# A change to a kernel

A Trainium2 kernel in raw Bass for eight cores. Each change is traced through the code before it is run; then its result is given, and at the end why.

## The inputs

From the reference program:

~~~python
kernel_name = 'mk_sandwich_d1_jaxref_1024_8283ee'
def setup_inputs(seed: int = 0):
    np.random.seed(seed)
    _w = jnp.asarray
    def _L0_attn_setup():
        import jax, jax.numpy as jnp
        import numpy as np
        D_MODEL = 1024
        N_HEADS = 16
        HEAD_DIM = 64
        WINDOW = 512
        ROPE_BASE = 10000.0
        def _rope_tables(L, hd, dtype):
            inv_freq = 1.0 / ROPE_BASE ** (jnp.arange(0, hd, 2, dtype=jnp.float32) / hd)
            freqs = jnp.arange(L, dtype=jnp.float32)[:, None] * inv_freq[None, :]
            cos = jnp.repeat(jnp.cos(freqs), 2, axis=-1).astype(dtype)
            sin = jnp.repeat(jnp.sin(freqs), 2, axis=-1).astype(dtype)
            return (cos, sin)
        def _rotate_half(x):
            x1 = x[..., ::2]
            x2 = x[..., 1::2]
            return jnp.stack((-x2, x1), axis=-1).reshape(x.shape)
        key = jax.random.key(seed)
        k1, k2, k3 = jax.random.split(key, 3)
        x = jax.random.normal(k1, (1, 4096, D_MODEL), jnp.float32)
        w_qkv = jax.random.normal(k2, (D_MODEL, 3 * D_MODEL), jnp.float32) * 0.02
        w_out = jax.random.normal(k3, (D_MODEL, D_MODEL), jnp.float32) * 0.02
        return {'x': x, 'w_qkv': w_qkv, 'w_out': w_out}
    _L0_attn_in = _L0_attn_setup()
    def _L0_ffn_setup():
        import jax, jax.numpy as jnp
        import numpy as np
        DIM = 1024
        def _reference_tuple_inner(x, W_r, W_k, W_v, mu_r, mu_k):
            B, T, C = x.shape
            x_prev = jnp.concatenate([jnp.zeros((B, 1, C), x.dtype), x[:, :-1, :]], axis=1)
            xr = mu_r * x + (1.0 - mu_r) * x_prev
            xk = mu_k * x + (1.0 - mu_k) * x_prev
            r = jax.nn.sigmoid(jnp.einsum('btc,dc->btd', xr, W_r))
            k = jnp.einsum('btc,dc->btd', xk, W_k)
            k_act = jnp.square(jax.nn.relu(k))
            out = r * jnp.einsum('btc,dc->btd', k_act, W_v)
            new_state = x[:, -1, :]
            return (out, new_state)
        key = jax.random.key(seed)
        ks = jax.random.split(key, 6)
        B, T, C = (8, 2048, DIM)
        x = jax.random.normal(ks[0], (B, T, C), dtype=jnp.float32)
        s = 1.0 / np.sqrt(C)
        W_r = jax.random.uniform(ks[1], (C, C), jnp.float32, -s, s)
        W_k = jax.random.uniform(ks[2], (C, C), jnp.float32, -s, s)
        W_v = jax.random.uniform(ks[3], (C, C), jnp.float32, -s, s)
        mu_r = jax.random.uniform(ks[4], (C,), jnp.float32)
        mu_k = jax.random.uniform(ks[5], (C,), jnp.float32)
        return {'x': x, 'W_r': W_r, 'W_k': W_k, 'W_v': W_v, 'mu_r': mu_r, 'mu_k': mu_k}
    _L0_ffn_in = _L0_ffn_setup()
    _d = {
        "L0_attn_x": _L0_attn_in["x"],
        "L0_attn_w_qkv": _L0_attn_in["w_qkv"],
        "L0_attn_w_out": _L0_attn_in["w_out"],
        "L0_ffn_W_r": _L0_ffn_in["W_r"],
        "L0_ffn_W_k": _L0_ffn_in["W_k"],
        "L0_ffn_W_v": _L0_ffn_in["W_v"],
        "L0_ffn_mu_r": _L0_ffn_in["mu_r"],
        "L0_ffn_mu_k": _L0_ffn_in["mu_k"],
    }
    _x0 = _d["L0_attn_x"]
    _d["L0_attn_x"] = jax.random.normal(jax.random.fold_in(jax.random.key(seed), 1), (4, 4096, 1024), dtype=_x0.dtype)
    del _x0
    return _d
~~~

## The kernel

This version passes the check below. Parts that the changes do not touch are left out, as marked.

~~~python
import numpy as np
import ml_dtypes
import concourse.bass as bass
import concourse.mybir as mybir
from concourse.bass_utils import run_bass_kernel_spmd
from contextlib import ExitStack
F32 = mybir.dt.float32
BF16 = mybir.dt.bfloat16
AF = mybir.ActivationFunctionType
ALU = mybir.AluOpType
AX = mybir.AxisListType
bfloat16 = ml_dtypes.bfloat16
D = 1024
NH = 16
HD = 64
EXT = 2560
NT = 20
QT0 = 3
NQ = NT - QT0
OUT_T = 2048
MASKV = -1e30
EPS = 1e-5
R = 6
XR = 5
RV = 6
PR = 4
TS = 16
LATE = 18
SEMS = (
# ... lines 30 to 37 left out
MM_SLOT = {"x": -2, "k0": 1, "k1": 2, "q0": 3, "kt": 5, "q1": 6, "v0": 8, "qt": 9, "v1": 11, "ot": 40,
           "w0": 44, "w1": 47}
STEP_SLOT = {"xload": -17, "tabload": -21, "stats1": -8, "rstd1": -7, "norm1": -6, "stats2a": 46,
             "stats2b": 48, "rstd2": 48, "nb2": 49, "apply2": 51, "add2": 52, "spill": 54}
HEAD_SLOT = {
# ... lines 43 to 51 left out
        "k0": 41, "k1": 42, "kt": 56, "q0": 45, "q1": 46, "qt": 58},
}
KG = 27
QG = 37
V0_SLOT = {"0": 59, "1": 60, "2": 62, "3": 64}
S_OFF = 12
EX_LAG = 2
PT_LAG = 3
AV_LAG = 9
OEV_LAG = 10
FK0 = 316
FK0_STEP = 2
FR0 = 334
F1 = 349
UNITS = [("fk", 0), ("fk", 1), ("fk", 2), ("fk", 3), ("fk", 4), ("fk", 5), ("fk", 6), ("fk", 7), ("fr", 0), ("fr", 1),
         ("fr", 2), ("fr", 3), ("fv", 0), ("fv", 1), ("fr", 4), ("fr", 5), ("fv", 2), ("fv", 3), ("fr", 6),
         ("fr", 7), ("fv", 4), ("fv", 5), ("fv", 6), ("fv", 7)]
EARLY_SLOT = {"stats3": 54, "rstd3": 56, "norm3": 58, "tx": 60}
MASK_OFF = 7
ITEM0 = {1: 320, 2: 345, 3: 369}
ITEM_STEP = {1: 3, 2: 2, 3: 3}
ITEM_SLOT = {"ld": -6, "stats3": -1, "rstd3": -1, "norm3": 1, "tx": 3}
MIX_START = {1: 337, 2: 358, 3: 382}
MIX_STEP = {1: 3, 2: 3, 3: 3}
DIF0 = 182
DIF_STEP = 16
POOL_STEP = 3
DIF_LEAD = 3
RMIX_LAG = 3
SMIX_LAG = 1
OUT_LAG = {"ff": 2, "rstd4": 2, "nb4": 3, "t2": 3, "ob": 5, "store": 12, "res": 0}
WF_SLOT = {"wfk": 305, "wfr": 316, "wfv": 327}
WF_STEP = 2
CAST0 = 80
CAST_STEP = 8
FULL_SLOT = 334
SPLIT = 640
HEAD_END = 59
N_FIRST = -30
def slot_table():
    table = {}
    for t in range(NT):
        steps = {} if t < QT0 else {w: TS * t + off for w, off in {**MM_SLOT, **STEP_SLOT}.items()}
        steps.update(HEAD_SLOT.get(t, {}))
        if t < 3:
            steps.update({"k0": KG + t, "k1": KG + t})
        elif t == 3:
            steps.update({"q0": QG, "q1": QG})
        if t == 0:
            steps.update({"v0": V0_SLOT["3"], "v1": V0_SLOT["3"]})
        for what, n in steps.items():
            assert (what, n) not in table
            table[(what, n)] = t
    for t in range(4, 8):
        table[("mask", TS * t + MASK_OFF)] = t
    for i in range(5):
        for what, off in EARLY_SLOT.items():
            table[(what, TS * (QT0 + i) + off)] = i
    for i in range(5, 17):
        sup, o = divmod(i - 1, 4)
        for what, off in ITEM_SLOT.items():
            table[(what, ITEM0[sup] + ITEM_STEP[sup] * o + off)] = i
    for c in range(8):
        for sup in range(1, 4):
            n = MIX_START[sup] + MIX_STEP[sup] * c // 2
            table[("mix", n)] = 8 * sup + c
            table[("dif", n - DIF_LEAD)] = 8 * sup + c
            table[("rmix", n + RMIX_LAG)] = 8 * sup + c
            table[("smix", n + SMIX_LAG)] = 8 * sup + c
        table[("dif", DIF0 + DIF_STEP * c)] = c
        for step in range(4):
            table[("pmix", DIF0 + DIF_STEP * c + POOL_STEP * (step + 1))] = 4 * c + step
    for sup in range(4):
        for i, (kind, j) in enumerate(UNITS):
            if sup > 0:
                n = F1 + 24 * (sup - 1) + i
            else:
                n = FK0 + FK0_STEP * i if i < 8 else FR0 + i - 8
            table[(kind, n)] = 8 * sup + j
            if kind == "fv":
                table[("ff", n + OUT_LAG["ff"])] = 8 * sup + j
                if j % 2 == 1:
                    for what in ("rstd4", "nb4", "t2", "ob", "store", "res"):
                        table[(what, n + OUT_LAG[what])] = 4 * sup + j // 2
    for what, n in WF_SLOT.items():
        for c in range(4):
            table[(what, n + WF_STEP * c)] = c
    for c in range(4):
        table[("vc", V0_SLOT[str(c)])] = c
    for i in range(24):
        table[("cast", CAST0 + CAST_STEP * i)] = i
    return table
AT = slot_table()
N_LAST = max(max(n for what, n in AT), TS * (NT - 1) + S_OFF + 15 + max(AV_LAG, OEV_LAG)) + 1
def tile_at(n, what):
    return AT.get((what, n))
HEAD_USES = {}
MM_ORDER = ("x", "k0", "k1", "q0", "kt", "q1", "vc", "v0", "qt", "v1", "ot", "w0", "w1", "tx", "fk", "fr", "fv")
def mm_units():
    table, uses, open_uses, count = {}, {}, {}, 0
    HEAD_USES.clear()
    for n in range(N_FIRST, N_LAST):
        for kind in MM_ORDER:
            t = tile_at(n, kind)
            if t is not None:
# ... lines 157 to 164 left out
                    table[(kind, t)] = (len(table), bank, open_uses[bank])
                    continue
                if n < HEAD_END:
                    bank = (6, 7, 0, 1, 2, 3, 4, 5)[count % (6 if open_uses else 8)]
                    HEAD_USES[bank] = uses.get(bank, 0) + 1
                elif n < FULL_SLOT:
                    bank = 6 + count % 2
                else:
                    bank = (6, 7, 0, 1, 2, 3)[count % 6]
                table[(kind, t)] = (len(table), bank, uses.get(bank, 0))
                uses[bank] = uses.get(bank, 0) + 1
                count += 1
    return table
MMI = mm_units()
def rope_units():
    table = {}
    for n in range(N_FIRST, N_LAST):
        for i, kind in enumerate(("k0", "k1", "q0", "q1")):
            t = tile_at(n, kind)
            if t is not None:
                table[(t, i)] = len(table)
    return table
ROPE = rope_units()
def mm_no(kind, t):
    return MMI[(kind, t)][0] + 1
def pair_no(t, p):
    return (t - QT0) * 8 + p
def head_at(n, lag):
    t, h = divmod(n - lag - S_OFF, TS)
    return (t, h) if QT0 <= t < NT else None
def head_no(t, h):
    return (t - QT0) * 16 + h
def group_no(t, g):
    return (t - QT0) * 2 + g
def rope_no(t, i):
    return ROPE[(t, i)]
def build_nc():
    nc = bass.Bass("TRN2", target_bir_lowering=False)
    d_x = nc.dram_tensor("x_ext", [EXT, D], F32, kind="ExternalInput").ap()
    d_wqkv = nc.dram_tensor("wqkv", [D, 3 * D], F32, kind="ExternalInput").ap()
    d_wout = nc.dram_tensor("wout", [D, D], F32, kind="ExternalInput").ap()
    d_wr = nc.dram_tensor("wr", [D, D], F32, kind="ExternalInput").ap()
    d_wk = nc.dram_tensor("wk", [D, D], F32, kind="ExternalInput").ap()
    d_wv = nc.dram_tensor("wv", [D, D], F32, kind="ExternalInput").ap()
    d_tabs = nc.dram_tensor("tabs", [128, EXT], F32, kind="ExternalInput").ap()
    d_mus = nc.dram_tensor("mus", [128, 16], F32, kind="ExternalInput").ap()
    d_consts = nc.dram_tensor("consts", [128, 8], F32, kind="ExternalInput").ap()
    d_ident = nc.dram_tensor("ident", [128, 128], BF16, kind="ExternalInput").ap()
    d_mq = nc.dram_tensor("mq", [128, 5 * 640], BF16, kind="ExternalInput").ap()
    d_out = nc.dram_tensor("out", [OUT_T, D], F32, kind="ExternalOutput").ap()
    d_wff = nc.dram_tensor("wff", [3, D, D], BF16, kind="Internal").ap()
    d_spill = nc.dram_tensor("x2spill", [NQ * 128, D], F32, kind="Internal").ap()
    es = ExitStack()
    S = {n: es.enter_context(nc.semaphore(n)) for n in SEMS}
# ... lines 219 to 225 left out
    with es:
        consts = es.enter_context(nc.sbuf_tensor("sb_consts", [128, 8], F32))
        mus = es.enter_context(nc.sbuf_tensor("sb_mus", [128, 16], F32))
        ident = es.enter_context(nc.sbuf_tensor("sb_ident", [128, 128], BF16))
        wbig = es.enter_context(nc.sbuf_tensor("wbig", [128, 24 * 1024], BF16))
        CE = consts[:, 2:3]
        CH = consts[:, 3:4]
        def wslice(base, c, lo, n):
            return wbig[:, base * 8192 + c * 1024 + lo:base * 8192 + c * 1024 + lo + n]
        with ExitStack() as p1:
            def sb(name, shape, dt):
                return p1.enter_context(nc.sbuf_tensor(name, shape, dt))
# ... lines 238 to 251 left out
            PT = sb("PT", [128, PR * 1280], BF16)
            onat = sb("onat", [128, 1024], BF16)
# ... lines 254 to 257 left out
            rs = sb("rs", [128, 32], F32)
            rl = sb("rl", [128, 16], F32)
# ... lines 260 to 263 left out
            PS = p1.enter_context(nc.psum_tensor("PS", [128, 4096], F32))
# ... lines 265 to 285 left out
            def mm_col(kind, t):
                return MMI[(kind, t)][1] * 512
            def empty_sem(kind, t):
                return S["free%d" % MMI[(kind, t)][1]]
            def empty_cnt(kind, t):
                return MMI[(kind, t)][2] + 1
            def wait_bank(pe, kind, t):
                bank, uses = MMI[(kind, t)][1:]
                if uses > 0:
                    pe.wait_ge(S["free%d" % bank], uses)
                if bank < 4 and uses == HEAD_USES.get(bank, 0):
                    pe.wait_ge(S["mx"], NQ * 16)
            def wait_head(pe, bank):
                if HEAD_USES.get(bank, 0) > 0:
                    pe.wait_ge(S["free%d" % bank], HEAD_USES[bank])
            def xsem(t):
                return S[("x0", "x1", "x2r", "x3", "x4")[t % XR]]
            def ptsem(pr):
                return S["pt%d" % (pr % PR)]
            def tabsem(t):
                return S["tab%d" % (t % 4)]
            def spsem(t):
                return S["spA"] if t % 2 == 0 else S["spB"]
            def odd_even_cnt(t, first):
                return 16 * ((t - first) // 2 + 1)
            def x_tile(t):
                return xb[:, (t % XR) * 1024:(t % XR) * 1024 + 1024]
            def xlt_part(t, lo, n):
                if t < 2:
                    return t1h[:, t * 1024 + lo:t * 1024 + lo + n]
                if t < 4:
                    return (onat if t == 2 else oTs)[:, lo:lo + n]
                return xlt[:, (t % 2) * 1024 + lo:(t % 2) * 1024 + lo + n]
            def stat(tab, t, k, n):
                return tab[:, (t % 2) * 16 + k:(t % 2) * 16 + k + n]
            def s_pieces(t, base):
                pieces = []
                for kb in range(5):
                    if t == QT0 and kb == 0:
                        continue
                    col = base + kb * 128
                    slot = (t - 4 + kb) % R
                    if pieces:
                        kb0, col0, n0 = pieces[-1]
                        if col0 // 512 == col // 512 and (t - 4 + kb0) % R + n0 == slot:
                            pieces[-1] = (kb0, col0, n0 + 1)
                            continue
                    pieces.append((kb, col, 1))
                return pieces
            def x2_tile(i):
                if i < 5:
                    return x_tile(i + QT0)
                if i < 9:
                    home = (tmpAB, tmpAB, xb, xb)[i - 5]
                    j = (i - 5) % 2
                else:
                    j = (i - 9) % 3 - 1
                    home = xb if j < 0 else tmpAB
                    j = 2 if j < 0 else j
                return home[:, j * 1024:(j + 1) * 1024]
            def xl2_part(i, lo, n):
                if i < 5:
                    return xl2a[:, lo:lo + n]
                return kqnat[:, (i % 2) * 1024 + lo:(i % 2) * 1024 + lo + n]
            def res_tile(g):
                return (kTf if g % 6 < 3 else vf)[:, (g % 3) * 1024:(g % 3) * 1024 + 1024]
            def stat2(tab, i, k, n):
                return tab[:, (i % 2) * 16 + k:(i % 2) * 16 + k + n]
            def spilled(eng, i):
                eng.wait_ge(spsem(i + QT0), odd_even_cnt(i + QT0, QT0))
# ... lines 356 to 412 left out
                    i = tile_at(n, "ld")
# ... lines 414 to 427 left out
                    g = tile_at(n, "res")
# ... lines 429 to 438 left out
                    g = tile_at(n, "store")
# ... lines 440 to 453 left out
            def transposes(pe, kind, t, src, base):
                col = 2 * mm_col(kind, t)
                for c in range(8):
                    last = pe.transpose(PSb[:, col + c * 128:col + (c + 1) * 128],
                                        src[:, base + c * 128:base + (c + 1) * 128], ident[:])
                last.then_inc(S["mm"], 1)
            def product(pe, kind, t, base, lo):
                col = mm_col(kind, t)
                for c in range(8):
                    last = pe.matmul(PSf[:, col:col + 512], xlt_part(t, c * 128, 128),
                                     wslice(base, c, lo, 512), start=(c == 0), stop=(c == 7))
                last.then_inc(S["mm"], 1)
            def inputs(pe, t):
                wait_bank(pe, "x", t)
                pe.wait_ge(S["xln"], t + 1)
                transposes(pe, "x", t, xln, (t % 2) * 1024)
            def partial(pe, kind, t, base, lo, cc):
                col = mm_col(kind, t)
                for c in (2 * cc, 2 * cc + 1):
                    last = pe.matmul(PSf[:, col:col + 512], xlt_part(t, c * 128, 128),
                                     wslice(base, c, lo, 512), start=(c == 0), stop=(c == 7))
                if cc == 3:
                    last.then_inc(S["mm"], 1)
            def head_keys(pe):
                for cc in range(4):
                    pe.wait_ge(S["wk%d" % cc], 16)
                    for t in range(3):
                        if cc == 0:
                            wait_bank(pe, "k0", t)
                            wait_bank(pe, "k1", t)
                            pe.wait_ge(empty_sem("x", t), empty_cnt("x", t))
                        partial(pe, "k0", t, 1, 0, cc)
                        partial(pe, "k1", t, 1, 512, cc)
                    if cc == 1:
                        inputs(pe, 3)
            def head_queries(pe):
                for cc in range(4):
                    pe.wait_ge(S["wq%d" % cc], 16)
                    if cc == 0:
                        wait_bank(pe, "q0", QT0)
                        wait_bank(pe, "q1", QT0)
                    partial(pe, "q0", QT0, 0, 0, cc)
                    partial(pe, "q1", QT0, 0, 512, cc)
            def head_values(pe, cc):
                pe.wait_ge(S["wv%d" % cc], 16)
                if cc == 0:
                    wait_bank(pe, "v0", 0)
                    wait_bank(pe, "v1", 0)
                partial(pe, "v0", 0, 2, 0, cc)
                partial(pe, "v1", 0, 2, 512, cc)
            def scores(pe, t, h):
                no = head_no(t, h)
                if h == 0:
                    pe.wait_ge(empty_sem("kt", t), empty_cnt("kt", t))
                    pe.wait_ge(empty_sem("qt", t), empty_cnt("qt", t))
                if no >= 2:
                    pe.wait_ge(S["mx"], no - 1)
                p, odd = divmod(h, 2)
                if no < 2:
                    wait_head(pe, 2 * odd)
                    wait_head(pe, 2 * odd + 1)
                qq = qO if odd else qE
                qc = (t % 2) * 1024 + p * 128
                for kb, col, nb in s_pieces(t, odd * 1024):
                    kc = (p * R + (t - 4 + kb) % R) * 128
                    last = pe.matmul(PSf[:, col:col + nb * 128], qq[:, qc:qc + 128],
                                     kT[:, kc:kc + nb * 128], start=True, stop=True)
                last.then_inc(S["sc"], 1)
            def weighted(pe, t, p):
                pr = pair_no(t, p)
                g = p // 4
                first_kb = 1 if t == QT0 else 0
                pe.wait_ge(ptsem(pr), 16 * (pr // PR + 1))
                if p == 0:
                    pe.wait_ge(empty_sem("v1", t), empty_cnt("v1", t))
                if p % 4 == 0 and group_no(t, g) < 2:
                    wait_head(pe, 4 + g)
                if p % 4 == 0 and group_no(t, g) >= 2:
                    pe.wait_ge(S["oev"], group_no(t, g) - 1)
                for odd in range(2):
                    h = 2 * p + odd
                    col = 2048 + g * 512 + (h % 8) * 64
                    for kb in range(first_kb, 5):
                        pc = (pr % PR) * 1280 + (odd * 5 + kb) * 128
                        vc = ((t - 4 + kb) % RV) * 1024 + h * 64
                        last = pe.matmul(PSf[:, col:col + 64], PT[:, pc:pc + 128], v_nat[:, vc:vc + 64],
                                         start=(kb == first_kb), stop=(kb == 4))
                last.then_inc(S["av"], 1)
            def tensor_program(pe):
                pe.wait_ge(S["setup"], 48)
                for n in range(N_FIRST, N_LAST):
# ... lines 545 to 589 left out
                    t = tile_at(n, "v1")
                    if t is not None and t > 0:
                        wait_bank(pe, "v1", t)
                        product(pe, "v1", t, 2, 512)
                    t = tile_at(n, "ot")
                    if t is not None:
                        wait_bank(pe, "ot", t)
                        pe.wait_ge(S["oev"], group_no(t, 1) + 1)
                        transposes(pe, "ot", t, onat, 0)
                    for h, kind in enumerate(("w0", "w1")):
                        t = tile_at(n, kind)
                        if t is not None:
                            if t == QT0:
                                pe.wait_ge(S["wo"], 64)
                            wait_bank(pe, kind, t)
                            pe.wait_ge(empty_sem("ot", t), empty_cnt("ot", t))
                            col = mm_col(kind, t)
                            for c in range(8):
                                last = pe.matmul(PSf[:, col:col + 512], oTs[:, c * 128:(c + 1) * 128],
                                                 wout_b[:, c * 1024 + h * 512:c * 1024 + h * 512 + 512],
                                                 start=(c == 0), stop=(c == 7))
                            last.then_inc(S["mm"], 1)
                    at = head_at(n, 0)
                    if at is not None:
                        scores(pe, *at)
                    at = head_at(n, AV_LAG)
                    if at is not None and at[1] % 2 == 1:
                        weighted(pe, at[0], at[1] // 2)
                    i = tile_at(n, "tx")
                    if i is not None:
                        wait_bank(pe, "tx", i)
                        pe.wait_ge(S["xl2"], i + 1)
                        col = 2 * mm_col("tx", i)
                        for c in range(8):
                            last = pe.transpose(PSb[:, col + c * 128:col + (c + 1) * 128], xl2_part(i, c * 128, 128),
                                                ident[:])
                        last.then_inc(S["mm"], 1)
                    u = tile_at(n, "fk")
                    if u is not None:
                        sup, j = divmod(u, 8)
                        if u == 0:
                            pe.wait_ge(S["wfk"], 64)
                        if u == 0:
                            pe.wait_ge(S["mix0"], 32)
# ... lines 634 to 637 left out
                        for c in range(8):
                            last = pe.matmul(PSf[:, col:col + 512], wslice(1, c, j * 128, 128),
                                             xk_home[sup][:, c * 512:c * 512 + 512], start=(c == 0), stop=(c == 7))
                        last.then_inc(S["mm"], 1)
                    u = tile_at(n, "fr")
                    if u is not None:
                        sup, j = divmod(u, 8)
                        o, h = divmod(j, 2)
                        if u == 0:
                            pe.wait_ge(S["wfr"], 64)
                        elif j == 0:
                            pe.wait_ge(S["mixr"], 8 * sup)
# ... lines 650 to 657 left out
                    if u is not None:
# ... lines 659 to 666 left out
                        for c in range(8):
                            last = pe.matmul(PSf[:, col:col + 512], kaT[:, c * 512 + o * 128:c * 512 + o * 128 + 128],
                                             wslice(2, c, h * 512, 512), start=(c == 0), stop=(c == 7))
                        last.then_inc(S["mm"], 1)
            def rope(ve, kind, t, i):
                no = rope_no(t, i)
# ... lines 673 to 675 left out
                if no >= 2:
                    ve.wait_ge(S["nat"], no - 1)
                ve.wait_ge(S["mm"], mm_no(kind, t))
                ve.tensor_tensor(bass.AP(tmpAB, toff, [[2048, 128], [64, 8], [32, 2], [1, 32]]),
                                 bass.AP(PS, base, [[4096, 128], [64, 8], [32, 2], [1, 32]]),
                                 bass.AP(tabs, tb, [[512, 128], [0, 8], [0, 2], [1, 32]]), ALU.mult)
                ve.tensor_tensor(bass.AP(tmpAB, 1024 + toff, [[2048, 128], [64, 8], [32, 2], [1, 32]]),
                                 bass.AP(PS, base + 32, [[4096, 128], [64, 8], [-32, 2], [1, 32]]),
                                 bass.AP(tabs, tb + 64, [[512, 128], [0, 8], [32, 2], [1, 32]]),
                                 ALU.mult).then_inc(empty_sem(kind, t), 1)
            def row_max(ve, t, h):
                no = head_no(t, h)
                lo = 128 if t == QT0 else 0
                mcol = (1 + t % 2 if 4 <= t <= 7 else 0) * 640
                ve.wait_ge(S["sc"], no + 1)
                if no == 0:
                    ve.wait_ge(S["masks"], 16)
                if 4 <= t <= 7 and h == 0:
                    ve.wait_ge(S["mask%d" % (t % 2)], 16 * (t // 2 - 1))
                if no >= 4:
                    ve.wait_ge(S["ex"], no - 3)
                col = (h % 2) * 1024
                dst = (no % 4) * 640
                ve.tensor_tensor_reduce(out=sneg[:, dst + lo:dst + 640], in0=PSf[:, col + lo:col + 640],
                                        in1=mqs[:, mcol + lo:mcol + 640], scale=-0.125, scalar=3e38,
                                        op0=ALU.add, op1=ALU.min,
                                        accum_out=nm[:, (t % 2) * 16 + h:(t % 2) * 16 + h + 1]).then_inc(S["mx"], 1)
            def stats3(ve, i):
                if i < 5:
                    ve.wait_ge(S["x2"], i + 1)
                else:
                    ve.wait_ge(S["ld%d" % ((i - 5) % 5)], 16 * ((i - 5) // 5 + 1))
                if i >= 7:
                    ve.wait_ge(S["nb3"], i - 6)
                ve.bn_stats(stat2(st3, i, 0, 6), x2_tile(i)[:, 0:512])
                ve.bn_stats(stat2(st3, i, 6, 6), x2_tile(i)[:, 512:1024])
                ve.drain()
                ve.bn_aggr(stat2(st3, i, 12, 2), stat2(st3, i, 0, 12)).then_inc(S["mv3"], 1)
            def norm3(ve, i):
                ve.wait_ge(S["rstd3"], i + 1)
                if i >= 1:
                    ve.wait_ge(S["mm"], mm_no("tx", i - 1))
                ve.tensor_scalar(xl2_part(i, 0, 1024), x2_tile(i), stat2(st3, i, 12, 1),
                                 stat2(st3, i, 14, 1), ALU.subtract, ALU.mult).then_inc(S["xl2"], 1)
            def mix_chunk(ve, u):
                sup, c = divmod(u, 8)
                cur = x2_home[sup]
                if c == 0:
                    ve.wait_ge(empty_sem("tx", 4 + 4 * sup), empty_cnt("tx", 4 + 4 * sup))
                    if sup == 1:
                        ve.wait_ge(S["av"], NQ * 8)
                        for pr in range(NQ * 8 - PR, NQ * 8):
                            ve.wait_ge(ptsem(pr), 16 * (pr // PR + 1))
                    if sup >= 2:
                        ve.wait_ge(S["mm"], mm_no("fr", (sup - 2) * 8 + 7))
                d = xr_half[sup % 2][:, c * 512:(c + 1) * 512]
                xp = bass.AP(x2T, cur + c * 520 + 7, [[8320, 128], [1, 512]])
# ... lines 733 to 735 left out
            def mix_receptance(gp, u):
                sup, c = divmod(u, 8)
                d = xr_half[sup % 2][:, c * 512:(c + 1) * 512]
                xp = bass.AP(x2T, x2_home[sup] + c * 520 + 7, [[8320, 128], [1, 512]])
                gp.wait_ge(S["mud"], u - 7)
                gp.wait_ge(S["mix"], u - 7)
                gp.tensor_tensor(d, mixfs[u % 2][:, 0:512], xp, ALU.add).then_inc(S["mixr"], 1)
            def scaled_difference(sc, u):
                sup, c = divmod(u, 8)
                if u == 8:
                    sc.wait_ge(S["mix0"], 32)
                    sc.wait_ge(empty_sem("q1", NT - 1), empty_cnt("q1", NT - 1))
                sc.wait_ge(S["dif"], u + 1)
                if u >= 10:
                    sc.wait_ge(S["mixr"], u - 9)
                sc.activation(mixfs[u % 2][:, 0:512], xr_half[sup % 2][:, c * 512:(c + 1) * 512], AF.Copy,
                              scale=mus[:, c:c + 1]).then_inc(S["mud"], 1)
# ... lines 753 to 756 left out
                    gp.wait_ge(empty_sem("tx", 4 + 4 * sup), empty_cnt("tx", 4 + 4 * sup))
# ... lines 758 to 768 left out
            def pool_mix(gp, v):
# ... lines 770 to 785 left out
                else:
                    gp.tensor_tensor(d, mixf[:], xp, ALU.add).then_inc(S["mix0"], 1)
                    if c == 7:
                        gp.wait_ge(S["mix0"], 32)
                        gp.tensor_copy(bass.AP(x2T, 7, [[8320, 128], [520, 8], [1, 1]]),
                                       bass.AP(x2T, 519, [[8320, 128], [520, 8], [1, 1]])).then_inc(S["mix0"], 1)
            def outputs(eng, g):
                lo = SPLIT if g == 15 else 0
                fo = (g % 2) * 1024
                eng.wait_ge(S["t2"], g + 1)
                eng.wait_ge(S["res%d" % (g % 6)], 16 * (g // 6 + 1))
                eng.tensor_tensor(res_tile(g)[:, lo:1024], res_tile(g)[:, lo:1024], ffb[:, fo + lo:fo + 1024],
                                  ALU.add).then_inc(S["ob" if g < 15 else "obl"], 1)
            def ff_out(ve, u):
                g, h = divmod(u, 2)
                col = mm_col("fv", u)
                ve.wait_ge(S["mm"], mm_no("fv", u))
                ve.wait_ge(empty_sem("fr", u), empty_cnt("fr", u))
                if u == 0:
                    ve.wait_ge(S["ex"], NQ * 16)
                if h == 0 and g >= 2:
                    ve.wait_ge(S["ob"], g - 1)
                fo = (g % 2) * 1024 + h * 512
                ve.tensor_tensor(ffb[:, fo:fo + 512], PSf[:, col:col + 512],
                                 rb[:, (u % 4) * 512:(u % 4) * 512 + 512], ALU.mult).then_inc(empty_sem("fv", u), 1)
                ve.drain()
                ve.bn_stats(stat2(st4, g, 6 * h, 6), ffb[:, fo:fo + 512])
                if h == 1:
                    ve.drain()
                    ve.bn_aggr(stat2(st4, g, 12, 2), stat2(st4, g, 0, 12)).then_inc(S["mv4"], 1)
            def vector_program(ve):
                for n in range(N_FIRST, N_LAST):
                    if n == 0:
                        ve.memset(qE[64:128, :], 0.0)
                        ve.memset(qO[0:64, :], 0.0).then_inc(S["consts_on"], 1)
                    at = head_at(n, 0)
                    if at is not None:
                        row_max(ve, *at)
                    at = head_at(n, OEV_LAG)
                    if at is not None and at[1] % 8 == 7:
                        t, h = at
                        g = h // 8
                        ve.wait_ge(S["av"], pair_no(t, h // 2) + 1)
                        ve.reciprocal(rl[:, g * 8:g * 8 + 8], rs[:, (t % 2) * 16 + 8 * g:(t % 2) * 16 + 8 * g + 8])
                        ve.drain()
                        if g == 0:
                            ve.wait_ge(S["mm"], mm_no("ot", t - 1) if t > QT0 else mm_no("v1", 2))
                        ve.tensor_tensor(bass.AP(onat, g * 512, [[1024, 128], [64, 8], [1, 64]]),
                                         bass.AP(PS, 2048 + g * 512, [[4096, 128], [64, 8], [1, 64]]),
                                         bass.AP(rl, g * 8, [[16, 128], [1, 8], [0, 64]]),
                                         ALU.mult).then_inc(S["oev"], 1)
                    for i, kind in ((0, "k0"), (1, "k1"), (2, "q0"), (3, "q1")):
                        t = tile_at(n, kind)
                        if t is not None:
                            if i == 0:
                                ve.wait_ge(tabsem(t), 16 * (t // 4 + 1))
                            rope(ve, kind, t, i)
# ... lines 843 to 850 left out
                    if t is not None:
                        ve.wait_ge(S["rstd1"], t + 1)
                        if t >= 2:
                            ve.wait_ge(S["mm"], mm_no("x", t - 2))
                        ve.tensor_scalar(xln[:, (t % 2) * 1024:(t % 2) * 1024 + 1024], x_tile(t), stat(st1, t, 12, 1),
                                         stat(st1, t, 14, 1), ALU.subtract, ALU.mult).then_inc(S["xln"], 1)
                    t = tile_at(n, "stats2a")
                    if t is not None:
# ... lines 859 to 866 left out
                    i = tile_at(n, "norm3")
                    if i is not None and i < 5:
                        norm3(ve, i)
                    i = tile_at(n, "stats3")
                    if i is not None:
                        stats3(ve, i)
                    u = tile_at(n, "ff")
                    if u is not None:
                        ff_out(ve, u)
                    g = tile_at(n, "nb4")
                    if g == 15:
                        ve.wait_ge(S["rstd4"], g + 1)
                        ve.scalar_tensor_tensor(stat2(st4, g, 15, 1), stat2(st4, g, 12, 1), -1.0, stat2(st4, g, 14, 1),
                                                ALU.mult, ALU.mult).then_inc(S["nbv"], 1)
                        left = ffb[:, (g % 2) * 1024:(g % 2) * 1024 + SPLIT]
                        ve.tensor_scalar(left, left, stat2(st4, g, 12, 1), stat2(st4, g, 14, 1),
# ... lines 883 to 887 left out
                    g = tile_at(n, "ob")
# ... lines 889 to 893 left out
            def rstd_of(sc, tab, t, done):
                sc.activation(stat(tab, t, 14, 1), stat(tab, t, 13, 1), AF.Ln, bias=CE, scale=1.0)
                sc.drain()
                sc.activation(stat(tab, t, 14, 1), stat(tab, t, 14, 1), AF.Exp, bias=0.0, scale=CH).then_inc(S[done], 1)
            def exps(sc, t, h):
                no = head_no(t, h)
                pr = no // 2
                lo = 128 if t == QT0 else 0
                sc.wait_ge(S["mx"], no + 1)
                if no == 0:
                    sc.wait_ge(S["pzero"], 1)
                if h % 2 == 0 and pr >= PR:
                    sc.wait_ge(ptsem(pr), 16 * (pr // PR))
                if h == 0 and t >= QT0 + 2:
                    sc.wait_ge(S["oev"], group_no(t - 2, 1) + 1)
                src = (no % 4) * 640
                dst = (pr % PR) * 1280 + (h % 2) * 640
                hc = (t % 2) * 16 + h
                sc.activation(Pn[:, dst + lo:dst + 640], sneg[:, src + lo:src + 640], AF.Exp,
                              bias=nm[:, hc:hc + 1], scale=-1.0, accum_out=rs[:, hc:hc + 1]).then_inc(S["ex"], 1)
            def x2T_out(sc, i):
                col = 2 * mm_col("tx", i)
                sc.wait_ge(S["mm"], mm_no("tx", i))
                src = PSb[:, col:col + 1024].rearrange("p (c f) -> p c f", c=8)
                if i == 0:
                    dst = bass.AP(x2T, 7, [[8320, 128], [520, 8], [1, 1]])
                    src = src[:, :, 127:128]
                else:
# ... lines 922 to 924 left out
                    if o == 0 and sup == 2:
                        sc.wait_ge(S["mm"], mm_no("fk", 7))
                    if o == 0 and sup == 3:
                        sc.wait_ge(S["mixr"], 8)
                        sc.wait_ge(S["dif"], 17)
                    dst = bass.AP(x2T, x2_home[sup] + 8 + o * 128, [[8320, 128], [520, 8], [1, 128]])
                sc.activation(dst, src, AF.Copy).then_inc(empty_sem("tx", i), 1)
            def kact_out(sc, u):
                sup, j = divmod(u, 8)
                col = mm_col("fk", u)
                sc.wait_ge(S["mm"], mm_no("fk", u))
                sc.activation(PSf[:, col:col + 512], PSf[:, col:col + 512], AF.Relu).then_inc(S["relu"], 1)
                sc.wait_ge(S["relu"], u + 1)
                if sup > 0 and j == 0:
                    sc.wait_ge(S["mm"], mm_no("fv", sup * 8 - 1))
                sc.activation(kaT[:, j * 512:(j + 1) * 512], PSf[:, col:col + 512],
                              AF.Square).then_inc(empty_sem("fk", u), 1)
            def sig_out(sc, u):
                col = mm_col("fr", u)
                r = rb[:, (u % 4) * 512:(u % 4) * 512 + 512]
                sc.wait_ge(S["mm"], mm_no("fr", u))
                if u == 0:
                    sc.wait_ge(S["mx"], NQ * 16)
                if u >= 4:
                    sc.wait_ge(empty_sem("fv", u - 4), empty_cnt("fv", u - 4))
                sc.activation(r, PSf[:, col:col + 512], AF.Sigmoid).then_inc(empty_sem("fr", u), 1)
# ... lines 951 to 987 left out
                    t = tile_at(n, "ot")
# ... lines 989 to 991 left out
                        sc.activation(oTs[:], PSb[:, col:col + 1024], AF.Copy).then_inc(empty_sem("ot", t), 1)
# ... lines 993 to 1010 left out
                    i = tile_at(n, "tx")
                    if i is not None:
                        x2T_out(sc, i)
                    i = tile_at(n, "norm3")
# ... lines 1015 to 1027 left out
                    i = tile_at(n, "rstd3")
# ... lines 1029 to 1036 left out
                    g = tile_at(n, "t2")
# ... lines 1038 to 1046 left out
            def rstd_pool(gp, tab, done):
                gp.tensor_scalar(tab[:, 14:15], tab[:, 13:14], EPS, 1.0, ALU.add, ALU.mult)
                gp.drain()
                gp.tensor_tensor(tab[:, 14:15], tab[:, 14:15], CH, ALU.pow).then_inc(S[done], 1)
                gp.drain()
            def scaled_mean(gp, tab, done):
                gp.tensor_scalar(tab[:, 15:16], tab[:, 12:13], tab[:, 14:15], -1.0, ALU.mult, ALU.mult).then_inc(
                    S[done], 1)
            def weight_load(gp, dst, src, sem, chunks=True):
                for c in range(4):
                    gp.dma_start(out=dst[:, 2 * c:2 * c + 2, :], in_=src[:, 2 * c:2 * c + 2, :]).then_inc(
                        S[sem + str(c) if chunks else sem], 16)
# ... lines 1059 to 1091 left out
                    i = tile_at(n, "rstd3")
# ... lines 1093 to 1116 left out
                    g = tile_at(n, "nb4")
# ... lines 1118 to 1124 left out
                    g = tile_at(n, "ob")
# ... lines 1126 to 1159 left out
def _consts_for(half):
    consts = np.zeros((128, 8), np.float32)
    consts[:, 2] = EPS
    consts[:, 3] = -0.5
    return consts
def _tabs_for(pos):
    p = np.maximum(pos, 0).astype(np.float64)
    inv_freq = 1.0 / 10000.0 ** (np.arange(0, HD, 2, dtype=np.float64) / HD)
    fr = p[:, None] * inv_freq[None, :]
    cos = np.cos(fr)
    sin = np.sin(fr)
    t = np.zeros((EXT, 128), np.float32)
    t[:, 0:32] = cos
    t[:, 32:64] = cos
    t[:, 64:96] = -sin
    t[:, 96:128] = sin
    return t
def _tabs_sbufmajor(t):
    out = np.zeros((128, EXT), np.float32)
    for j in range(NT):
        out[:, j * 128:(j + 1) * 128] = t[j * 128:(j + 1) * 128, :]
    return out
def _mq_for(half):
    ii = np.arange(128)
    first = np.where(ii[None, :] >= ii[:, None] + 1, 0.0, MASKV).astype(np.float32)
    diag = np.where(ii[None, :] <= ii[:, None], 0.0, MASKV).astype(np.float32)
    out = np.zeros((128, 5, 640), np.float32)
    out[:, :, 0:128] = first[:, None, :]
    out[:, :, 512:640] = diag[:, None, :]
    if half == 0:
        for q in range(4):
            out[:, q, 0:(4 - q) * 128] = MASKV
    return out.reshape(128, 5 * 640).astype(bfloat16)
# ... lines 1193 to 1205 left out
    for core in range(8):
# ... lines 1207 to 1221 left out
    res = run_bass_kernel_spmd(nc, in_maps, core_ids=list(range(8)))
    out = np.zeros((4, 4096, D), np.float32)
    for core in range(8):
# ... lines 1225 to 1228 left out
~~~

## The check

Each version is built for the chip and then run in the instruction-level simulator with its race detector on. The run must end, and the outputs must be finite and agree with the reference within bounds. A version can fail by a data race, a semaphore race, a deadlock, NaN or inf, wrong values, a read of memory that it has not written, or a refusal by the build. The simulator fills memory that was never written with NaN and refuses most reads of bytes that still belong to an earlier tile.

## Change 1, to the kernel above

~~~diff
--- before.py
+++ after.py
@@ -55,11 +55,11 @@
 QG = 37
 V0_SLOT = {"0": 59, "1": 60, "2": 62, "3": 64}
 S_OFF = 12
+MX_LAG = 0
 EX_LAG = 2
 PT_LAG = 3
 AV_LAG = 9
-OEV_LAG = 10
-FK0 = 316
+FK0 = 318
 FK0_STEP = 2
 FR0 = 334
 F1 = 349
@@ -68,23 +68,25 @@
          ("fr", 7), ("fv", 4), ("fv", 5), ("fv", 6), ("fv", 7)]
 EARLY_SLOT = {"stats3": 54, "rstd3": 56, "norm3": 58, "tx": 60}
 MASK_OFF = 7
-ITEM0 = {1: 320, 2: 345, 3: 369}
-ITEM_STEP = {1: 3, 2: 2, 3: 3}
-ITEM_SLOT = {"ld": -6, "stats3": -1, "rstd3": -1, "norm3": 1, "tx": 3}
-MIX_START = {1: 337, 2: 358, 3: 382}
-MIX_STEP = {1: 3, 2: 3, 3: 3}
+ITEM0 = {1: 319, 2: 341, 3: 366}
+ITEM_STEP = {1: 5, 2: 2, 3: 3}
+ITEM_SLOT = {"ld": -6, "stats3": -1, "rstd3": -1, "norm3": 0, "tx": 3}
+MIX_START = {1: 338, 2: 358, 3: 382}
+MIX_STEP = {1: 3, 2: 4, 3: 3}
 DIF0 = 182
 DIF_STEP = 16
-POOL_STEP = 3
+POOL_STEP = 5
 DIF_LEAD = 3
-RMIX_LAG = 3
-SMIX_LAG = 1
-OUT_LAG = {"ff": 2, "rstd4": 2, "nb4": 3, "t2": 3, "ob": 5, "store": 12, "res": 0}
-WF_SLOT = {"wfk": 305, "wfr": 316, "wfv": 327}
+RMIX_LAG = 4
+SMIX_LAG = 3
+OUT_LAG = {"ff": 2, "rstd4": 2, "nb4": 2, "t2": 3, "ob": 6, "store": 13, "res": -5}
+WF_SLOT = {"wfk": 306, "wfr": 317, "wfv": 327}
 WF_STEP = 2
 CAST0 = 80
 CAST_STEP = 8
-FULL_SLOT = 334
+FULL_SLOT = 332
+ALL_SLOT = 346
+V_END = 66
 SPLIT = 640
 HEAD_END = 59
 N_FIRST = -30
@@ -142,7 +144,7 @@
         table[("cast", CAST0 + CAST_STEP * i)] = i
     return table
 AT = slot_table()
-N_LAST = max(max(n for what, n in AT), TS * (NT - 1) + S_OFF + 15 + max(AV_LAG, OEV_LAG)) + 1
+N_LAST = max(max(n for what, n in AT), TS * (NT - 1) + S_OFF + 15 + AV_LAG + 1 + MX_LAG) + 1
 def tile_at(n, what):
     return AT.get((what, n))
 HEAD_USES = {}
@@ -168,9 +170,9 @@
                     bank = (6, 7, 0, 1, 2, 3, 4, 5)[count % (6 if open_uses else 8)]
                     HEAD_USES[bank] = uses.get(bank, 0) + 1
                 elif n < FULL_SLOT:
-                    bank = 6 + count % 2
+                    bank = 6 + count % 2 if n < V_END else 4 + count % 4
                 else:
-                    bank = (6, 7, 0, 1, 2, 3)[count % 6]
+                    bank = (6, 7, 4, 5, 0, 2)[count % 6] if n < ALL_SLOT else (6, 7, 4, 5, 0, 2, 1, 3)[count % 8]
                 table[(kind, t)] = (len(table), bank, uses.get(bank, 0))
                 uses[bank] = uses.get(bank, 0) + 1
                 count += 1
@@ -194,8 +196,24 @@
     return (t, h) if QT0 <= t < NT else None
 def head_no(t, h):
     return (t - QT0) * 16 + h
-def group_no(t, g):
-    return (t - QT0) * 2 + g
+def score_col(no):
+    return no % 2 * 1024
+def weighted_no(t, p):
+    return 2 * pair_no(t, p) + 1 + AV_LAG + p % 2
+def weighted_col(t, p):
+    return score_col(weighted_no(t, p)) + 640 + p // 2 % 2 * 128
+def evict_no(t, p):
+    return (t - QT0) * 4 + (2, 3, 6, 7).index(p)
+def pair_at(n, lag):
+    no = n - S_OFF - lag - TS * QT0
+    for odd in range(2):
+        t, h = divmod(no - AV_LAG - odd, 16)
+        if 0 <= t < NQ and h % 4 == 1 + 2 * odd:
+            return QT0 + t, h // 2
+    return None
+def evict_at(no):
+    at = pair_at(no + S_OFF + TS * QT0, 0)
+    return evict_no(*at) if at is not None and at[1] in (2, 3, 6, 7) else None
 def rope_no(t, i):
     return ROPE[(t, i)]
 def build_nc():
@@ -295,9 +313,22 @@
                     pe.wait_ge(S["free%d" % bank], uses)
                 if bank < 4 and uses == HEAD_USES.get(bank, 0):
                     pe.wait_ge(S["mx"], NQ * 16)
+                    if bank % 2 == 1:
+                        pe.wait_ge(S["oev"], NQ * 4)
             def wait_head(pe, bank):
                 if HEAD_USES.get(bank, 0) > 0:
                     pe.wait_ge(S["free%d" % bank], HEAD_USES[bank])
+            def wait_scores_read(pe, no):
+                if no < 2:
+                    wait_head(pe, 2 * no)
+                    wait_head(pe, 2 * no + 1)
+                else:
+                    pe.wait_ge(S["mx"], min(no - 1, NQ * 16))
+                    for last in (no - 2, no - 4):
+                        e = evict_at(last)
+                        if e is not None:
+                            pe.wait_ge(S["oev"], e + 1)
+                            break
             def xsem(t):
                 return S[("x0", "x1", "x2r", "x3", "x4")[t % XR]]
             def ptsem(pr):
@@ -506,33 +537,25 @@
                 if h == 0:
                     pe.wait_ge(empty_sem("kt", t), empty_cnt("kt", t))
                     pe.wait_ge(empty_sem("qt", t), empty_cnt("qt", t))
-                if no >= 2:
-                    pe.wait_ge(S["mx"], no - 1)
+                wait_scores_read(pe, no)
                 p, odd = divmod(h, 2)
-                if no < 2:
-                    wait_head(pe, 2 * odd)
-                    wait_head(pe, 2 * odd + 1)
                 qq = qO if odd else qE
                 qc = (t % 2) * 1024 + p * 128
-                for kb, col, nb in s_pieces(t, odd * 1024):
+                for kb, col, nb in s_pieces(t, score_col(no)):
                     kc = (p * R + (t - 4 + kb) % R) * 128
                     last = pe.matmul(PSf[:, col:col + nb * 128], qq[:, qc:qc + 128],
                                      kT[:, kc:kc + nb * 128], start=True, stop=True)
                 last.then_inc(S["sc"], 1)
             def weighted(pe, t, p):
                 pr = pair_no(t, p)
-                g = p // 4
                 first_kb = 1 if t == QT0 else 0
                 pe.wait_ge(ptsem(pr), 16 * (pr // PR + 1))
                 if p == 0:
                     pe.wait_ge(empty_sem("v1", t), empty_cnt("v1", t))
-                if p % 4 == 0 and group_no(t, g) < 2:
-                    wait_head(pe, 4 + g)
-                if p % 4 == 0 and group_no(t, g) >= 2:
-                    pe.wait_ge(S["oev"], group_no(t, g) - 1)
+                wait_scores_read(pe, weighted_no(t, p))
                 for odd in range(2):
                     h = 2 * p + odd
-                    col = 2048 + g * 512 + (h % 8) * 64
+                    col = weighted_col(t, p) + odd * 64
                     for kb in range(first_kb, 5):
                         pc = (pr % PR) * 1280 + (odd * 5 + kb) * 128
                         vc = ((t - 4 + kb) % RV) * 1024 + h * 64
@@ -594,7 +617,7 @@
                     t = tile_at(n, "ot")
                     if t is not None:
                         wait_bank(pe, "ot", t)
-                        pe.wait_ge(S["oev"], group_no(t, 1) + 1)
+                        pe.wait_ge(S["oev"], evict_no(t, 7) + 1)
                         transposes(pe, "ot", t, onat, 0)
                     for h, kind in enumerate(("w0", "w1")):
                         t = tile_at(n, kind)
@@ -609,12 +632,12 @@
                                                  wout_b[:, c * 1024 + h * 512:c * 1024 + h * 512 + 512],
                                                  start=(c == 0), stop=(c == 7))
                             last.then_inc(S["mm"], 1)
+                    at = pair_at(n, 0)
+                    if at is not None:
+                        weighted(pe, *at)
                     at = head_at(n, 0)
                     if at is not None:
                         scores(pe, *at)
-                    at = head_at(n, AV_LAG)
-                    if at is not None and at[1] % 2 == 1:
-                        weighted(pe, at[0], at[1] // 2)
                     i = tile_at(n, "tx")
                     if i is not None:
                         wait_bank(pe, "tx", i)
@@ -694,12 +717,26 @@
                     ve.wait_ge(S["mask%d" % (t % 2)], 16 * (t // 2 - 1))
                 if no >= 4:
                     ve.wait_ge(S["ex"], no - 3)
-                col = (h % 2) * 1024
+                col = score_col(no)
                 dst = (no % 4) * 640
                 ve.tensor_tensor_reduce(out=sneg[:, dst + lo:dst + 640], in0=PSf[:, col + lo:col + 640],
                                         in1=mqs[:, mcol + lo:mcol + 640], scale=-0.125, scalar=3e38,
                                         op0=ALU.add, op1=ALU.min,
                                         accum_out=nm[:, (t % 2) * 16 + h:(t % 2) * 16 + h + 1]).then_inc(S["mx"], 1)
+            def attended(ve, t, p):
+                pr = pair_no(t, p)
+                g = p // 4
+                ve.wait_ge(S["av"], pr + 1)
+                if p % 4 == 2:
+                    ve.wait_ge(S["ex"], head_no(t, 8 * g + 7) + 1)
+                    ve.reciprocal(rl[:, 8 * g:8 * g + 8], rs[:, (t % 2) * 16 + 8 * g:(t % 2) * 16 + 8 * g + 8])
+                    ve.drain()
+                    if g == 0:
+                        ve.wait_ge(S["mm"], mm_no("ot", t - 1) if t > QT0 else mm_no("v1", 2))
+                ve.tensor_tensor(bass.AP(onat, (p - 2) * 128, [[1024, 128], [256, 2], [64, 2], [1, 64]]),
+                                 bass.AP(PS, weighted_col(t, p - 2), [[4096, 128], [128, 2], [64, 2], [1, 64]]),
+                                 bass.AP(rl, (p - 2) * 2, [[16, 128], [4, 2], [1, 2], [0, 64]]),
+                                 ALU.mult).then_inc(S["oev"], 1)
             def stats3(ve, i):
                 if i < 5:
                     ve.wait_ge(S["x2"], i + 1)
@@ -818,22 +855,12 @@
                     if n == 0:
                         ve.memset(qE[64:128, :], 0.0)
                         ve.memset(qO[0:64, :], 0.0).then_inc(S["consts_on"], 1)
-                    at = head_at(n, 0)
+                    at = head_at(n, MX_LAG)
                     if at is not None:
                         row_max(ve, *at)
-                    at = head_at(n, OEV_LAG)
-                    if at is not None and at[1] % 8 == 7:
-                        t, h = at
-                        g = h // 8
-                        ve.wait_ge(S["av"], pair_no(t, h // 2) + 1)
-                        ve.reciprocal(rl[:, g * 8:g * 8 + 8], rs[:, (t % 2) * 16 + 8 * g:(t % 2) * 16 + 8 * g + 8])
-                        ve.drain()
-                        if g == 0:
-                            ve.wait_ge(S["mm"], mm_no("ot", t - 1) if t > QT0 else mm_no("v1", 2))
-                        ve.tensor_tensor(bass.AP(onat, g * 512, [[1024, 128], [64, 8], [1, 64]]),
-                                         bass.AP(PS, 2048 + g * 512, [[4096, 128], [64, 8], [1, 64]]),
-                                         bass.AP(rl, g * 8, [[16, 128], [1, 8], [0, 64]]),
-                                         ALU.mult).then_inc(S["oev"], 1)
+                    at = pair_at(n, MX_LAG)
+                    if at is not None and at[1] in (2, 3, 6, 7):
+                        attended(ve, *at)
                     for i, kind in ((0, "k0"), (1, "k1"), (2, "q0"), (3, "q1")):
                         t = tile_at(n, kind)
                         if t is not None:
@@ -905,7 +932,7 @@
                 if h % 2 == 0 and pr >= PR:
                     sc.wait_ge(ptsem(pr), 16 * (pr // PR))
                 if h == 0 and t >= QT0 + 2:
-                    sc.wait_ge(S["oev"], group_no(t - 2, 1) + 1)
+                    sc.wait_ge(S["oev"], evict_no(t - 2, 7) + 1)
                 src = (no % 4) * 640
                 dst = (pr % PR) * 1280 + (h % 2) * 640
                 hc = (t % 2) * 16 + h
~~~

### Trace

1. Hunks in order.
   - Constants: `OEV_LAG` is replaced by `MX_LAG = 0`. `FK0`, `ITEM0`, `MIX_*`, `POOL_STEP`, lags, `OUT_LAG` and `WF_SLOT` move slots. `FULL_SLOT` becomes 332; `ALL_SLOT` 346 and `V_END` 66 are new.
   - `mm_units`: banks 4 and 5 join the pool from slot 66, then 0 and 2 from 332, then 1 and 3 from 346.
   - Helpers `score_col`, `weighted_no`, `weighted_col`, `evict_no`, `pair_at`, `evict_at` replace `group_no`.
   - `wait_bank` adds an `oev` wait; `wait_scores_read` is new.
   - `scores`, `weighted`: attention outputs move from banks 4-5 to the tails of banks 1 and 3. `weighted` is issued before `scores`.
   - `attended` replaces the group eviction; `oev` now counts 4 per tile.
   - The `exps` and `ot` waits use `evict_no`.

2. Columns. Scores for even `no` occupy 0..639, for odd `no` 1024..1663. `weighted_col` is base + 640 + {0,128}, plus 64 for odd heads, so 640..895 or 1664..1919. These lie in banks 1 and 3. Score block kb=4 sits at 512..639 of the same bank, disjoint columns. Each head's AV chain is 4 or 5 matmuls of 64 columns with `start` on its first. The Trainium skill's PSUM page says `first_mm` clears the bits of the whole bank and quadrants but not the data. Chains in one bank are sequential on TensorE and each completes before the next starts, so no partial sum is broken.

3. `weighted_no`. For p even: 2*pair+1+9+0, even, base 0. For p odd: 2*pair+11; pair=1 gives 13, and generally 2*pair+11 is odd, base 1024? For p even, 2*pair+10 is even. So even pairs use bank 1, odd pairs bank 3. `p // 2 % 2` gives p=0,1 → offset 0 and p=2,3 → offset 128. `attended` at p reads p-2 and p: col(p-2), stride 128, count 2. For p=2 that covers p=0 and 2; p=3 covers 1 and 3; p=6 covers 4 and 6. The parities agree.

4. `pair_at(n,0)`: no = n-S_OFF-48. For odd=0, no-9 must have h%4==1, so h=1,5,9,13 gives p=0,2,4,6; then no = 16t+2p+1+9, which is `weighted_no` for p even. For odd=1, no-10 has h%4==3, so p=1,3,5,7 at no = 2*pair+1+10. The two agree. One n cannot match both: no even for odd=0, odd for odd=1. Pairs run at no=10, 13, 14, 17, 18, 21, in order p0, p1, p2, p3, p4, p5. `av` order is therefore pair order, and `pr + 1` counts correctly.

5. Eviction order. p=2 at 14, p=3 at 17, p=6 at 22, p=7 at 25, next tile p=2 at 30. `evict_no` is 0,1,2,3,4, monotone. The slot position used in `attended` is the same n as `weighted`, with `row_max(no)` before it on VectorE and `weighted` before `scores(no)` on TensorE.

6. Does the order deadlock? On VectorE at slot no, `row_max` waits `sc` ≥ no+1. On TensorE at that slot, `weighted` waits `mx` ≥ no-1, which is heads to no-2, and then `scores(no)`. `weighted` also waits `pt` of its pair; that needs exps of head 2*pair+1 = no-9 or no-10, long past. `attended` waits `av`, issued before. `ex` for head 8g+7: for p=2 (no=14), `head_no` 7+1, satisfied by exps of head 7, which needs `mx` 8. For p=6 (no=22), head 15. No cycle appears. The exps at h=0 of t≥5 wait `oev` for tile t-2 p=7, slot 16(t-2-3)+25, while the exp's head is 16(t-3): 32 against 25 for t=5. It precedes.

7. Is a bank conflict possible between `attended`'s read of bank 1 and PE writes? At no=14 `attended` reads bank 1 (cols 640..895). PE next writes banks 0-1 at `scores(16)`, whose wait is `mx` ≥ 15 and, for last=14, `evict_at(14)`=0, so `oev` ≥ 1. `scores(14)` at the same slot follows `weighted` on PE. VectorE's `row_max(14)` precedes `attended`, so both are done reading before 16. But does `scores(14)` write bank 1 while `attended(14)` reads? `attended` follows `row_max(14)` on the in-order VectorE queue, which waits `sc` ≥ 15, so `scores(14)` has finished. At no=15 PE uses banks 2-3. `weighted` at no=18 (p=4) writes bank 1 with `wait_scores_read(18)`: last=16 gives None; last=14 gives `oev` ≥ 1. p=4 starts offset 0, whose eviction was that one. It closes.

8. Odd side: evict at 17 (p=3), reads bank 3. `scores(19)`: last=17 gives e=1, `oev` ≥ 2. At no=21 (p=5), last=19 None and last=17 gives e=1. At 23, last=21 None (p=5 is not in the evict tuple), last=19 None; earlier waits hold by PE order. Evict at 25, then 27 waits.

9. `weighted` with `mx` ≥ no-1: `row_max(no-2)` read the bank before `weighted(no)` writes it. `row_max(no-1)` is in the other bank pair. Then `scores(no)` writes 0..639 in the bank that `weighted` just wrote, both TensorE at full rows; the PSUM page says matmuls complete in program order. With `scores(16)` written between p=0 (10) and eviction at 14, columns 640+ are untouched; only bits are cleared.

10. Tail. The last head is no=271; the last pair (t=19, p=7) is at 256+14+11=281, beyond it. `min(no - 1, NQ * 16)` caps `mx` at 272. For no=281: last=279 or 277. 277: p=5, None. 278 = 256+22 is p=6. `N_LAST` covers TS*19+12+15+9+1+1 = 342, and slot 281+12+48=341 is included.
    `attended(281)` reads bank 3 at slot 341 after waiting `av`. From 332 the pool uses banks 0 and 2, whose scores end with `mx` = 272, covered by `wait_bank`. Banks 1 and 3 start at slot 346 with `oev` ≥ 68 = 17*4. These waits are conditioned on `uses == HEAD_USES`, the first later use.

11. Does the pool use of bank 0 from slot 332 collide with remaining scores or hang? Last `scores` is at slot 271+60=331. Slot 332 is later on PE, with `mx` ≥ 272 made at VectorE slot 331. Order holds.

12. Banks 4 and 5 from slot 66. The old AV use is gone; `wait_head(4+g)` goes with it. Pool users wait `free` ≥ `uses`, which counts head uses because `uses` is shared. The first weighted is at slot 70, in bank 1. `wait_scores_read(10)` has `mx` ≥ 9, and `scores(0)`, `scores(1)` had `wait_head` on 0-3. `HEAD_USES` is filled for n < 59, but the open units (lines 157-164, `v0`, `v1` of tile 0, slots 59-64) are left out. Does tile 0's value unit sit in a bank 0-3? From slot 59 to `V_END` the choice is `6 + count % 2`, so while units are open banks 4 and 5 are avoided and the open units appear to be held in 4 and 5. V ends at slot 64, and `V_END` 66 follows it. Their evictions would increment `free4` and `free5`; `open_uses[bank]` is the use count given to them. Does `uses[4]` include that open use? The filling lines are left out. Previously `weighted` waited `HEAD_USES[4]`, so the hidden code had some accounting for it; whether `uses` as well is incremented is not shown.

13. If `uses` missed one, a pool unit at 66 would wait one increment too few, and `empty_cnt` would be off. The printed `wait_head` compared `free` with `HEAD_USES`, which the general branch sets from `uses + 1`; no printed line decides it for the open units. Nothing here shows an error.

14. Softmax sums: `rs` for heads 0..7 waits `ex`; previously `av` implied it. `rl` cols 8g are overwritten at p=2 of the next tile, after the last readers on VectorE, with a `drain` of `attended` in between. `reciprocal` then `drain`. `rl` AP for p=2: offset 0, stride 4 (heads 0,1,4,5); p=3: offset 2 (heads 2,3,6,7). `onat` offset 0 or 128 with stride 256 matches heads 0,1,4,5 at 64 each. For p=6 offset 512, `rl` offset 8. Values fit. Patterns are [128][2][2][64], with one PSUM input.

15. `onat` reuse: `attended` at g=0 waits `ot` of t-1, which is slot 16(t-1)+40. Eviction p=2 of t is at 16(t-3)+14+60 = 16t+26; `ot(t-1)` is 16t+24, earlier. `ot(t)` at 16t+40 waits `evict_no(t,7)` at slot 16(t-3)+25+60 = 16t+37. Before it. For t=3, `mm_no("v1", 2)` is unchanged; `xlt_part` keeps tile 2 in `onat`, tile 3 in `oTs`.

16. End phase. `norm3` offset 0 against `stats3`/`rstd3` -1 keeps order; `ITEM_STEP` 5 gives `tx` at 322..337 for sup 1. `MIX_START[1]` 338, `dif` at 335 for c=0. `mix_chunk` c==0 waits `tx` item 4+4*sup = 8, at slot 337. The position of `mix_chunk` in `vector_program` is partly left out. If `dif` (335) is `mix_chunk`'s slot, does a stall of VectorE there come before `norm3(8)`? Item 8 is o=3: `norm3` at 319+15=334, before 335. For sup 2: `norm3(12)` at 347, `dif` at 355. Sup 3: `norm3(16)` 375, `dif` 379. For `sup==1` it waits `av` ≥ NQ*8, done by PE slot 341; PE needs `attended` only for `oev`. But VectorE at slot 335 would wait for pair 135 at PE slot 341, and PE pairs before it use `wait_scores_read`.

17. Can that cycle? Evictions p=6 and p=7 of t=19 are VectorE slots 338 and 341, after 335. PE at slot 338 (no=278): last=276 is None (evict no pattern 16t+{14,17,22,25}: 270, 273, 278, 281); last=274 None. At 341 (no=281): 279, 277 None. So no PE pair up to 341 waits on `oev` 67 or 68. Other PE work between 335 and 341: `ot(19)` is at slot 344, after. `fk` units from 318 step 2 need `free` banks by ScalarE. `fr` units at 334.. need ScalarE `sig_out`, whose u≥4 waits `fv` eviction by VectorE `ff`: `fr` 4 is `UNITS` index 14, slot 342, after 341. `w0`, `w1` of t=18 are at 332, 335; their `stats2a` 334 and `stats2b` 336 sit on VectorE. The `w1(18)` bank must be freed before its next user; banks (6,7,4,5,0,2) turn over six units.

18. Units from 335 to 341: w1(18) 335, then tx(8) 337, `fr` 335..341 (seven, to index 7 only for `fr` 0-3 at 342-345; index i≥8 means `FR0 + i - 8`, so `fr`0-3 at 334-337, `fv`0,1 at 338, 339, `fr`4,5 at 340, 341). Thus step 17's slot for `fr` 4 is wrong. Sequence: fr0 334, w1 335, fr1 335, fr2 336, tx8 and fr3 337, fv0 338, fv1 339, fr4 340, fr5 341. Within six banks, fv0 reuses fr0's bank, fv1 reuses w1(18)'s bank. Thus PE at 339 waits for the eviction of w1(18), which is on VectorE at slot 16*18+48=336 only if `stats2b` makes it.

19. If it does, VectorE at 335 (`dif` u=8) would wait `av` ≥ 136, reached at PE slot 341, behind fv1 at 339, which would wait w1(18)'s release at VectorE slot 336. That would be a cycle. However `weighted` is issued before `fk`/`fr`/`fv` within a slot, not across slots, so 341 stays after 339. Is `mix_chunk` on VectorE at `dif`? The name takes `ve` and contains the `av` wait; the `difference` helper is left out and it too has a `tx` wait, on `gp`. `mix_chunk` may run at `mix` (338). At 338, `stats2b` of w1(18), at 336, has already passed. PE until 341 then needs fr4 (340), reusing fr1's bank, and fr5 (341), fr2's, both ScalarE. fv0 needs `kact_out` results and fv1 w1. No VectorE work past 338 is needed by PE until 341.

20. The names decide the variant: `difference` with `gp.wait_ge(empty_sem("tx",...))` is GpSimd, using the `dif` slot and semaphore; `scaled_difference` waits `dif`. `mix_chunk` uses slot `mix`. At 338 ScalarE must reach what PE needs: `sig_out(0..3)`, `kact_out`. `sig_out(4)` waits `fv`0's release at VectorE `ff` slot 340, but fr4's bank release is only needed by users beyond 341. fr4 itself takes fr1's bank. This closes under the slots shown.

21. Weighing. The riskiest access is `attended`'s read of banks 1 and 3 amid score writes, closed by `pe.wait_ge(S["oev"], e + 1)`. The hidden open-unit accounting and the dense slots near 335-341 leave residual doubt. Nothing printed fails, so a pass is forecast.

Verdict before the run: it passes the check (chance of passing: 66 in 100).

### Result

The version passed the check.

## Why change 1 passed

A near version failed with a data race:

~~~text
PsumBankConflict: PSUM bank conflict (core 0): PE WRITE(PS) and the earlier DVE READ(PS) both use PSUM bank 3, partitions 0-31, and nothing orders them: the earlier instruction is DVE instruction #950 and engine PE is only synchronized with DVE instructions through #949.
Prior Instruction I-8280 : DVE TensorTensor out=[dt.bfloat16@onat_set+128:[[1024, 128], [256, 2], [1, 128]]] in=[dt.float32@PS_set+1664:[[4096, 128], [1, 256]], dt.float32@rl_set+2:[[16, 128], [4, 2], [1, 2], [0, 64]]] op=AluOpType.mult  update:S[oev]++1
[cut]
~~~

From that version to this one:

~~~diff
--- before.py
+++ after.py
@@ -60,5 +60,5 @@
 PT_LAG = 3
 AV_LAG = 9
-FK0 = 316
+FK0 = 318
 FK0_STEP = 2
 FR0 = 334
@@ -69,21 +69,21 @@
 EARLY_SLOT = {"stats3": 54, "rstd3": 56, "norm3": 58, "tx": 60}
 MASK_OFF = 7
-ITEM0 = {1: 320, 2: 345, 3: 369}
-ITEM_STEP = {1: 3, 2: 2, 3: 3}
-ITEM_SLOT = {"ld": -6, "stats3": -1, "rstd3": -1, "norm3": 1, "tx": 3}
-MIX_START = {1: 337, 2: 358, 3: 382}
-MIX_STEP = {1: 3, 2: 3, 3: 3}
+ITEM0 = {1: 319, 2: 341, 3: 366}
+ITEM_STEP = {1: 5, 2: 2, 3: 3}
+ITEM_SLOT = {"ld": -6, "stats3": -1, "rstd3": -1, "norm3": 0, "tx": 3}
+MIX_START = {1: 338, 2: 358, 3: 382}
+MIX_STEP = {1: 3, 2: 4, 3: 3}
 DIF0 = 182
 DIF_STEP = 16
-POOL_STEP = 3
+POOL_STEP = 5
 DIF_LEAD = 3
-RMIX_LAG = 3
-SMIX_LAG = 1
-OUT_LAG = {"ff": 2, "rstd4": 2, "nb4": 3, "t2": 3, "ob": 5, "store": 12, "res": 0}
-WF_SLOT = {"wfk": 305, "wfr": 316, "wfv": 327}
+RMIX_LAG = 4
+SMIX_LAG = 3
+OUT_LAG = {"ff": 2, "rstd4": 2, "nb4": 2, "t2": 3, "ob": 6, "store": 13, "res": -5}
+WF_SLOT = {"wfk": 306, "wfr": 317, "wfv": 327}
 WF_STEP = 2
 CAST0 = 80
 CAST_STEP = 8
-FULL_SLOT = 334
+FULL_SLOT = 332
 ALL_SLOT = 346
 V_END = 66
@@ -325,7 +325,9 @@
                 else:
                     pe.wait_ge(S["mx"], min(no - 1, NQ * 16))
-                    e = evict_at(no - 2)
-                    if e is not None:
-                        pe.wait_ge(S["oev"], e + 1)
+                    for last in (no - 2, no - 4):
+                        e = evict_at(last)
+                        if e is not None:
+                            pe.wait_ge(S["oev"], e + 1)
+                            break
             def xsem(t):
                 return S[("x0", "x1", "x2r", "x3", "x4")[t % XR]]
~~~

The weak place is the last tile's tail. Pair 3's eviction, `attended(19, 3)` at number 273, reads columns 1664 to 1919 of `PS` (bank 3). Pair 5's `weighted`, number 277, rewrites columns from 1664 in that bank. In earlier tiles the scores two numbers after an eviction wait on it: `scores(19)` looks at 17. The last scores are number 271, so no `scores(275)` looks at 273 ahead of pair 5.

The near version tested only `evict_at(no - 2)`, and 275 is no eviction. Its `mx` wait was `min(276, 272)` = 272, met by `row_max(271)`, which VectorE issues before `attended(273)`. The message fits: the DVE read is `onat_set+128`, `PS_set+1664`, `rl_set+2`, pair 3's operands, and PE is synchronized only through #949, one short of #950. It does not print the PE write. In every earlier tile the scores two numbers later wait on pair 3's eviction before PE writes bank 3 again, so only tile 19 has such a write that nothing orders, and the first one is pair 5's.

This version's `for last in (no - 2, no - 4):` reaches 273 and waits `oev` ≥ 66. Pair 4 at 274 likewise reaches 270, though `row_max(271)`, issued after that eviction, already covers it.

The message applies the rule of the skill's PSUM page, that engines must be ordered per bank and quadrant; here the columns overlap as well. The other hunks moved too, and no run isolates this one.

On a chip. No chip run of this version is shown, and a pass in the simulator leaves that open.

The trace in hindsight. Steps 7 and 8 decided it: pairs 4 and 5 reach the eviction four numbers back. Step 10 took the tail only at 281 and missed that 277 has no scores before it to carry the wait. Step 17, "slot 342, after 341", is false: `fr` 4 is `FR0 + 14 - 8` = 340, as step 18 corrects. Step 18, "`fr` 0-3 at 342-345", is false: they run at 334 to 337, as its own sequence then says. Step 9 puts `scores(16)` between 10 and 14, which is false: `scores(10)`, `scores(12)` and `scores(14)` lie there, and `scores(16)` comes after that eviction and waits on it. Step 14's "overwritten at p=2 of the next tile" holds only for g=0; for g=1 it is p=6. Steps 12, 13, 19 and 20 rested on left-out lines; the pass settles, for the simulator, that bank accounting and the slots near 335 neither race nor hang.

To carry over. When a wait is carried by the next periodic instruction on a bank, run the last iteration after that instruction has stopped, and check that the remaining writers still wait on the last reader.
